# A change to a kernel

A Trainium2 kernel in raw Bass. Each change is traced through the code before it is run; then its result is given, and at the end why.

## The inputs

From the reference program:

~~~python
kernel_name = 'mk_sandwich_d1_jaxref_r4_61a4e9'
~~~

The reference program's inputs, by name, type and shape:

~~~text
L0_attn_x: float32 [8, 512, 256]
L0_attn_W_in: float32 [256, 1024]
L0_attn_b_in: float32 [1024]
L0_attn_conv_w: float32 [512, 1, 4]
L0_attn_conv_b: float32 [512]
L0_attn_W_bc: float32 [512, 1024]
L0_attn_b_bc: float32 [1024]
L0_attn_log_decay: float32 [512]
L0_attn_W_out: float32 [512, 256]
L0_attn_b_out: float32 [256]
L0_ffn_attention_mask: float32 [4, 1, 1024, 1024]
L0_ffn_position_ids: int32 [4, 1024]
L0_ffn_router_w: float32 [256, 1]
L0_ffn_router_b: float32 [1]
L0_ffn_wq: float32 [256, 256]
L0_ffn_wk: float32 [256, 256]
L0_ffn_wv: float32 [256, 256]
L0_ffn_wo: float32 [256, 256]
L0_ffn_w1: float32 [256, 1024]
L0_ffn_w2: float32 [1024, 256]
L0_ffn_ln1: float32 [256]
L0_ffn_ln2: float32 [256]
~~~

## The kernel

This version passes the check below. Parts that the changes do not touch are left out, as marked.

~~~python
from contextlib import ExitStack
import numpy as np
import concourse.bass as bass
from concourse import mybir
P = 128
NB, NT, D = 8, 512, 256
DI, TAPS = 512, 4
H, HD, F = 16, 16, 1024
NP_ROWS, S_TAB = 4, 1024
SLOTS = int(0.125 * NT)
KC = SLOTS - 1
TT = NT // P
KD, KI, KF = D // P, DI // P, F // P
PAIRS = NB // 2
# ... lines 15 to 25 left out
PAY = D + 20
TCW = PAY - C_COS
HALF = HD // 2
K_ID, K_TRI, K_IOTA, K_INV, K_MROW, K_OROW, K_HEAD, K_SEL = 0, 128, 640, 704, 712, 744, 776, 784
K_ALL = 785
R_BIN, R_BBC, R_CB, R_LD, R_LN1, R_LN2, R_ALL = 0, 8, 16, 20, 24, 26, 28
# ... lines 32 to 53 left out
        self.sem, self.n, self.index = sem, len(events), {e: k + 1 for k, e in enumerate(events)}
    def at(self, rep, event=None):
        return rep * self.n + (self.index[event] if event is not None else self.n)
def began(rep):
    return not isinstance(rep, int) or rep >= 0
def build(nc, x, W_in, b_in, conv_w, conv_b, W_bc, b_bc, log_decay, W_out, b_out, mask, pos, router_w,
          router_b, wq, wk, wv, wo, w1, w2, ln1, ln2, consts, out):
    ctx = ExitStack()
    with ctx:
        def sb(name, shape, dt=F32):
            return ctx.enter_context(nc.sbuf_tensor(name, [P] + list(shape), dt))
        def semaphore(name):
            return ctx.enter_context(nc.semaphore(name))
        def signal(name, events):
            return Signal(semaphore(name), events)
        WinH, WinL = sb("WinH", [KD, 2 * DI], F32R), sb("WinL", [KD, 2 * DI], F32R)
        WbcH, WbcL = sb("WbcH", [KI, 2 * DI], F32R), sb("WbcL", [KI, 2 * DI], F32R)
        WoutH, WoutL = sb("WoutH", [KI, D], F32R), sb("WoutL", [KI, D], F32R)
        Wqkv, Wo = sb("Wqkv", [KD, 3 * D]), sb("Wo", [KD, D])
        W1, W2 = sb("W1", [KD, F]), sb("W2", [KF, D])
        K = sb("K", [K_ALL])
        ident = K[:, K_ID:K_ID + P]
        cols = sb("cols", [R_ALL])
        convw = sb("convw", [KI, TAPS])
        rw, bout, rb = sb("rw", [D]), sb("bout", [D]), sb("rb", [1])
        decay, hbin, vbias = sb("decay", [KI]), sb("hbin", [KI]), sb("vbias", [KI])
        tokc = sb("tokc", [NB, TT, TCW])
        X = sb("X", [2, TT, D])
        LNH, LNL = sb("LNH", [KD, NT], F32R), sb("LNL", [KD, NT], F32R)
        U = sb("U", [2, TAPS - 1 + NT])
        V = sb("V", [2, NT])
        S = sb("S", [2, NT])
        SH, SL = sb("SH", [KI, NT], F32R), sb("SL", [KI, NT], F32R)
        G = sb("G", [KI, NT])
        Y = sb("Y", [2, NT])
        rows = Y[:, 0, 0:P]
        posi = Y[:, 0, P:2 * P].bitcast(I32)
        posf = Y[:, 0, 2 * P:3 * P]
        YH, YL = sb("YH", [KI, NT], F32R), sb("YL", [KI, NT], F32R)
        A = sb("A", [TT, D])
        HB = sb("HB", [TT, D])
        XR, junk = HB, HB[:, 0:2, :].rearrange("p i d -> p (i d)")
# ... lines 96 to 102 stand in the diff
        used = [0]
        def carve(n):
            used[0] += n
            assert used[0] <= 7168
            return big[:, used[0] - n:used[0]]
        GS, MR, HS, HN = carve(PAY), carve(NT), carve(D), carve(D)
# ... lines 109 to 121 left out
        rawbc = big[:, 2048:6144].rearrange("p (k n) -> p k n", k=KI)
        rawout = big[:, 6144:7168].rearrange("p (k n) -> p k n", k=KI)
        idx = sb("idx", [2], U32)
        bst, bmv, bve, brs, bss, bws = (sb("bst", [6]), sb("bmv", [2]), sb("bve", [1]), sb("brs", [1]),
                                        sb("bss", [1]), sb("bws", [1]))
        spare = sb("spare", [2])
        mx, rden = sb("mx", [H]), sb("rden", [H])
        bhalf = half[:, 0:1]
        ang = A[:, 0, :].rearrange("p (r f) -> p r f", f=HALF)
        trn = A[:, 1, :].rearrange("p (r f) -> p r f", f=HALF)
        red = A[:, 2, :].rearrange("p (r f) -> p r f", f=HALF)
        bank = [ctx.enter_context(nc.psum_tensor(f"bank{i}", [P, 512], F32)) for i in range(8)]
        TURN, B5, B6, B7 = bank[4], bank[5], bank[6], bank[7]
        s_k, s_vec, s_win, s_wbc, s_wout, s_wb = (semaphore(n) for n in (
            "consts_in", "vectors_in", "win_in", "wbc_in", "wout_in", "wb_in"))
        x_in, xr_in, out_stored, mask_in, scattered = (semaphore(n) for n in (
# ... lines 138 to 167 stand in the diff
                        + [f"hot{i}" for i in T4])
        bpe = signal("slots_pe", ["gather", "hnT", "maskT", "qk", "v", "mask", "qkT", "s0", "s1", "at0", "at1", "pv",
                                  "oT", "wo", "hn2T", "w1a", "w1b", "w2"])
        bact = signal("slots_act", ["gs", "hnT", "hnTT0", "hnTT1", "v00", "v01", "v10", "v11", "ms", "qT", "exp", "at0", "oT", "hn2T",
# ... lines 172 to 175 left out
        bpool = signal("slots_roots", ["h", "hn", "hn2", "f"])
        x_rows = x.rearrange("b (i p) d -> b p i d", p=P)
        out_rows = out.rearrange("b (i p) d -> b p i d", p=P)
# ... lines 179 to 193 stand in the diff
                if name in BEFORE:
                    if not first:
                        do(name, t - 1, 1 - q, k)
                elif name in NEXT:
                    if not last:
# ... lines 199 to 217 stand in the diff
            for n in range(1, 14):
                do("slots", PAIRS - 1, 0, n)
        def is_row(t, n):
# ... lines 221 to 228 stand in the diff
                sp.dma_start(rows[r:r + n, :], v.rearrange("(r p) -> r p", p=P)).then_inc(s_vec, 16)
            sp.dma_start(posi[0:16, :], pos[:, 0:NT].rearrange("b (i p) -> b i p", p=P)).then_inc(s_vec, 16)
            sp.dma_start(convw[:, :, :], conv_w.rearrange("(c p) o j -> p c (o j)", p=P)).then_inc(s_vec, 16)
            sp.dma_start(rw[:, :], router_w.rearrange("d o -> o d").to_broadcast([P, D])).then_inc(s_vec, 16)
            sp.dma_start(bout[:, :], b_out.rearrange("(o d) -> o d", o=1).to_broadcast([P, D])).then_inc(s_vec, 16)
            sp.dma_start(rb[:, :], router_b.rearrange("(o d) -> o d", o=1).to_broadcast([P, 1])).then_inc(s_vec, 16)
            sp.dma_start(rawbc, W_bc.rearrange("(k p) n -> p k n", p=P)).then_inc(s_wbc, 16)
            sp.dma_start(rawout, W_out.rearrange("(k p) n -> p k n", p=P)).then_inc(s_wout, 16)
            sp.dma_start(X[:, 1], x_rows[1]).then_inc(x_in, 16)
            for j, w in enumerate((wq, wk, wv)):
                sp.dma_start(Wqkv[:, :, j * D:(j + 1) * D], w.rearrange("(k p) n -> p k n", p=P)).then_inc(s_wb, 16)
            sp.dma_start(Wo[:, :, :], wo.rearrange("(k p) n -> p k n", p=P)).then_inc(s_wb, 16)
            sp.dma_start(W1[:, :, :], w1.rearrange("(k p) n -> p k n", p=P)).then_inc(s_wb, 16)
            sp.dma_start(W2[:, :, :], w2.rearrange("(k p) n -> p k n", p=P)).then_inc(s_wb, 16)
            def residual(t):
                if began(t - 1):
                    sp.wait_ge(ranked.sem, ranked.at(t - 1))
                sp.dma_start(XR[:, :, :], x_rows[t]).then_inc(xr_in, 16)
# ... lines 247 to 252 stand in the diff
                sp.dma_start(out_rows[t], A[:, :, :]).then_inc(out_stored, 16)
            residual(0)
# ... lines 255 to 273 left out
        def _(pe):
            def split_product(o, wh, wl, ah, al, n_k, w_cols, a_cols, done, weights_move):
                n = 0
                for k in range(n_k):
                    for w, a in ((wh, ah), (wh, al), (wl, ah)):
                        ws, as_ = w[:, k, w_cols], a[:, k, a_cols]
                        l, r = (as_, ws) if weights_move else (ws, as_)
                        mm = pe.matmul(o, l, r, start=(n == 0), stop=(n == 3 * n_k - 1))
                        n += 1
                mm.then_inc(done, 1)
            pe.wait_ge(s_k, 16)
            pe.wait_ge(s_vec, 16 * 11)
            pe.transpose(TURN[:, 0:R_ALL], rows[0:R_ALL, :], ident[0:R_ALL, 0:R_ALL]).then_inc(set_pe.sem, 1)
            pe.wait_ge(set_dve.sem, set_dve.at(0, "pos"))
# ... lines 288 to 294 stand in the diff
                        if began(t - 3):
                            pe.wait_ge(ranked.sem, ranked.at(t - 3, "tie3"))
                    if began(t - 1):
                        pe.wait_ge(ln_lo.sem, ln_lo.at(t - 1))
                else:
                    pe.wait_ge(ln_hi.sem, ln_hi.at(t, "k0"))
                    pe.wait_ge(ln_lo.sem, ln_lo.at(t, "k0"))
# ... lines 302 to 331 stand in the diff
                    split_product(bank[i // 2][:, (i % 2) * D:(i % 2 + 1) * D], WoutH, WoutL, YH, YL, KI,
                                  slice(0, D), slice(i * P, (i + 1) * P), wout.sem, True)
            def bc(t, c, j):
                if c == 0 and j == 0:
# ... lines 336 to 348 stand in the diff
                    pe.wait_ge(ssm.sem, ssm.at(t, f"c{c - 2}"))
                m = 4 * j + c
                split_product(bank[b][:, :], WbcH, WbcL, SH, SL, KI, slice(m * P, (m + 1) * P),
                              slice(0, NT), wbc.sem, False)
            def spread(t, q):
                pe.wait_ge(post.sem, post.at(t, "wb"))
# ... lines 355 to 364 left out
                pe.wait_ge(x1_out.sem, x1_out.at(r * 2 + 1, "x1"))
# ... lines 366 to 372 left out
                pe.wait_ge(bdve.sem, bdve.at(r, "hn"))
# ... lines 374 to 456 left out
                mm.then_inc(bpe.sem, 1)
            B = [b1, b2, b3, b4, b5, b6, b7, b8, b9, b10, b11, b12]
# ... lines 459 to 466 stand in the diff
                    bc(t, k, "bc".index(name))
                elif name == "spread":
                    spread(t, q)
                elif name == "slots" and k <= len(B):
                    B[k - 1](t)
            run_all(pe, do)
        @block.scalar
# ... lines 474 to 491 stand in the diff
                    act.wait_ge(win.sem, win.at(t - 1))
                act.copy(LNH[:, k, :], TURN[:, :]).then_inc(ln_hi.sem, 1)
            def u(t, c):
# ... lines 495 to 530 stand in the diff
                if c >= 2:
                    act.wait_ge(y_lo.sem, y_lo.at(t, f"{c - 2}"))
                else:
                    if began(t - 1):
                        act.wait_ge(y_lo.sem, y_lo.at(t - 1, f"{c + 2}"))
                act.activation(Y[:, c % 2, :], bank[2 * (c % 2)][:, :], ACT.Identity,
                               bias=cols[:, R_BBC + c:R_BBC + c + 1]).then_inc(b_out_.sem, 1)
            def yhi(t, c):
# ... lines 539 to 573 left out
            def b8(r):
                act.wait_ge(bpe.sem, bpe.at(r, "hn2T"))
                act.copy(HT, B6[:, 0:D].rearrange("p (k n) -> p k n", k=KD)).then_inc(bact.sem, 1)
            def b9(r):
                for g in range(2):
                    act.wait_ge(bpe.sem, bpe.at(r, "w1a" if g == 0 else "w1b"))
                    act.activation(GE[:, 4 * g:4 * g + 4, :], bank[6 + g][:, :].rearrange("p (h n) -> p h n", h=4),
                                   ACT.Gelu_apprx_tanh).then_inc(bact.sem, 1)
            AT_STEP = {1: b1, 2: b2, 3: b3, 4: b4, 5: b5, 6: b6, 8: b7, 10: b8, 11: b9}
            def do(name, t, q, k):
# ... lines 584 to 596 stand in the diff
                    yhi(t, k)
                elif name == "slots" and k in AT_STEP:
                    AT_STEP[k](t)
# ... lines 600 to 610 stand in the diff
                pool.tensor_tensor(YL[:, c, :], Y[:, c % 2, :], YH[:, c, :].bitcast(F32), ALU.subtract).then_inc(y_lo.sem, 1)
            def post_a(t, q):
                if q == 0 and not is_row(t, 0):
                    if began((t // 2 if isinstance(t, int) else pair[0]) - 1):
                        pool.wait_ge(bpe.sem, bpe.at((t // 2 if isinstance(t, int) else pair[0]) - 1, "mask"))
                if is_row(t, 0):
# ... lines 617 to 629 stand in the diff
                pool.wait_ge(bdve.sem, bdve.at(r, event))
                pool.tensor_tensor(brs[:, :], bve[:, :], bhalf, ALU.pow).then_inc(bpool.sem, 1)
# ... lines 632 to 636 left out
            def b13(r):
# ... lines 638 to 640 left out
                pool.tensor_tensor(spare[:, 1:2], bhalf, bhalf, ALU.mult)
                pool.indirect_dma_start(out_flat, bass.IndirectOffsetOnAxis(ap=idx[:, 1:2], axis=0),
# ... lines 643 to 651 stand in the diff
                elif name == "post_a":
                    post_a(t, q)
# ... lines 654 to 662 stand in the diff
                    if k == 1:
                        pair[0] = t + 1
                        b1(t)
                    elif k == 9:
                        broot(t, "ss2ve")
                    elif k == 13:
                        b13(t)
            pool.wait_ge(set_dve.sem, set_dve.at(0, "half"))
            run_all(pool, do)
        @block.vector
        def _(dve):
            n_set = [0]
            def setup(ins):
                n_set[0] += 1
                ins.then_inc(set_dve.sem, 1)
                dve.wait_ge(set_dve.sem, n_set[0])
# ... lines 679 to 707 stand in the diff
                pb = tpos[:, :].unsqueeze(2).to_broadcast([P, NB * TT, HALF])
                fb = K[:, K_INV:K_INV + HALF].unsqueeze(1).to_broadcast([P, NB * TT, HALF])
                setup(dve.tensor_tensor(ang, pb, fb, ALU.mult))
                for shift, dst in ((0.25, red), (0.0, ang)):
# ... lines 712 to 714 left out
                    src = ang
                    for part in (PI_A, PI_B, PI_C, PI_D):
                        setup(dve.scalar_tensor_tensor(dst, trn, -part, src, ALU.mult, ALU.add))
                        src = dst
# ... lines 719 to 734 left out
            def statistics(which, sig, t, tag, src, eps, name):
                for i in T4:
                    dve.bn_stats(stats[:, which, i, :], src(i)).then_inc(sig.sem, 1)
                dve.wait_ge(sig.sem, sig.at(t, f"{tag[0]}3"))
                carry()
                for i in T4:
# ... lines 741 to 755 stand in the diff
            def convolve(t, c):
                for j in range(TAPS - 1):
                    if j == 0:
                        dve.wait_ge(u_out.sem, u_out.at(t, f"v{c}"))
                    else:
# ... lines 761 to 770 stand in the diff
                                       ALU.mult, ALU.add).then_inc(ssm.sem, 1)
            def c_and_gate(t, c):
                dve.wait_ge(wbc.sem, wbc.at(t, f"c{c}"))
                dve.wait_ge(ssm.sem, ssm.at(t, f"scan{c}"))
                dve.scalar_tensor_tensor(Y[:, c % 2, :], bank[2 * (c % 2) + 1][:, :],
                                         cols[:, R_BBC + KI + c:R_BBC + KI + c + 1], Y[:, c % 2, :],
                                         ALU.add, ALU.mult).then_inc(ssm.sem, 1)
                dve.wait_ge(g_out.sem, g_out.at(t, f"g{c}"))
# ... lines 779 to 781 left out
            def post_a(t):
                if is_row(t, 0):
                    dve.wait_ge(set_act.sem, set_act.at(0, "cos"))
                if began(t - 1):
                    dve.wait_ge(out_stored, (t - 1) * 16 + 16)
                for i in T4:
                    if i % 2 == 0:
                        dve.wait_ge(wout.sem, wout.at(t, f"{i + 1}"))
                    dve.tensor_tensor(A[:, i, :], bank[i // 2][:, (i % 2) * D:(i % 2 + 1) * D], bout[:, :],
# ... lines 791 to 819 stand in the diff
                    dve.tensor_scalar(junk[:, :], TURN[:, :], w(i), None, ALU.is_ge, ALU.add,
                                      accum_out=nge[:, i:i + 1]).then_inc(ranked.sem, 1)
                    dve.wait_ge(ranked.sem, ranked.at(t, f"nge{i}"))
                    n = NT - P * i
                    dve.scalar_tensor_tensor(junk[:, 0:n], TURN[:, P * i:NT], w(i), K[:, K_TRI:K_TRI + n],
                                             ALU.is_equal, ALU.mult, accum_out=tie[:, i:i + 1]).then_inc(ranked.sem, 1)
                dve.wait_ge(ranked.sem, ranked.at(t, "tie3"))
                dve.tensor_tensor(rank[:, :], nge[:, :], tie[:, :], ALU.subtract).then_inc(ranked.sem, 1)
                dve.tensor_scalar(pay[:, q, :, C_UNSEL], nge[:, :], float(KC), None, ALU.is_gt).then_inc(ranked.sem, 1)
                dve.wait_ge(ranked.sem, ranked.at(t, "rank"))
# ... lines 830 to 832 left out
            def link(ins, r, event):
                ins.then_inc(bdve.sem, 1)
                dve.wait_ge(bdve.sem, bdve.at(r, event))
            def b1(r):
# ... lines 837 to 839 left out
                dve.wait_ge(bdve.sem, bdve.at(r, "st"))
                carry()
                link(dve.bn_aggr(bmv[:, :], bst[:, :]), r, "ag")
# ... lines 843 to 849 stand in the diff
                link(dve.tensor_scalar(bve[:, :], bss[:, :], 1.0 / D, 1e-6, ALU.mult, ALU.add), r, ss + "ve")
                dve.wait_ge(bpool.sem, bpool.at(r, hn))
                link(dve.tensor_scalar(HN, src, brs[:, 0:1], None, ALU.mult), r, hn)
# ... lines 853 to 913 left out
            def b13(r):
                dve.wait_ge(bpool.sem, bpool.at(r, "f"))
                link(dve.tensor_scalar(FS, FS, bmv[:, 0:1], brs[:, 0:1], ALU.subtract, ALU.mult), r, "fn")
                dve.tensor_tensor(OS, FS, GS[:, 0:D], ALU.add).then_inc(bdve.sem, 1)
# ... lines 918 to 951 stand in the diff
                    AT_STEP[k](t)
            run_all(dve, do)
# ... lines 954 to 969 left out
~~~

## The check

Each version is built for the chip and then run in the instruction-level simulator with its race detector on. The run must end, and the outputs must be finite and agree with the reference within bounds. A version can fail by a data race, a semaphore race, a deadlock, NaN or inf, wrong values, a read of memory that it has not written, or a refusal by the build. The simulator fills memory that was never written with NaN and refuses most reads of bytes that still belong to an earlier tile.

## Change 1, to the kernel above

~~~diff
--- before.py
+++ after.py
@@ -96,7 +96,8 @@
         pay = sb("pay", [2, TT, PAY])
         onehot = sb("onehot", [2, TT, SLOTS])
         tpos = sb("tpos", [NB * TT])
-        stats, mv, ve, rs = sb("stats", [4, TT, 6]), sb("mv", [4, TT, 2]), sb("ve", [4, TT]), sb("rs", [4, TT])
+        stats, mv, ve, rs = sb("stats", [3, TT, 6]), sb("mv", [3, TT, 2]), sb("ve", [4, TT]), sb("rs", [4, TT])
+        neg, negr = sb("neg", [3, TT]), sb("negr", [3, TT])
         half = sb("half", [TT])
         nge, tie, rank = sb("nge", [TT]), sb("tie", [TT]), sb("rank", [TT])
         big = sb("big", [7168])
@@ -138,30 +139,31 @@
             "x_in", "xr_in", "out_stored", "mask_in", "scattered"))
         set_pe = signal("set_pe", ["vectors", "positions"])
         set_act = signal("set_act", ["win", "edecay", "hbin", "wbc", "wout", "sin", "cos"])
-        set_dve = signal("set_dve", ["half", "pos", "cols", "pad", "win", "ed1", "decay", "vb1", "vbias", "wbc", "wout",
-                                     "tokpos", "rows"] + [f"ang{i}" for i in range(17)]
+        set_pool = signal("set_pool", ["wbc"])
+        set_dve = signal("set_dve", ["half", "pos", "cols", "tokpos", "win", "pad", "vb1", "vbias", "ed1", "decay",
+                                     "wout", "rows"] + [f"ang{i}" for i in range(17)]
                          + ["ln1a", "ln1b", "ln2a", "ln2b", "zero", "one0", "one1", "sczero"])
         T4, C4 = range(TT), range(KI)
-        pre = signal("norm_x", [f"{k}{i}" for k in ("st", "ag") for i in T4] + ["ve"] + [f"ln{i}" for i in T4])
-        roots = signal("roots", ["x"])
-        roots_post = signal("roots_post", ["a", "x1", "h"])
+        pre = signal("norm_x", [f"{k}{i}" for k in ("st", "ag") for i in T4] + ["ve", "neg"])
+        roots = signal("roots", ["x", "mx"])
+        x_norm = signal("x_norm", [f"{i}" for i in T4])
+        roots_post = signal("roots_post", ["a", "ma", "x1", "mx1", "h"])
         turned = signal("turned", ["t0", "t1"])
         ln_hi, ln_lo = signal("ln_hi", ["k0", "k1"]), signal("ln_lo", ["k0", "k1"])
-        win = signal("win", [f"u{c}" for c in C4] + [f"g{c}" for c in C4])
+        win = signal("win", [f"{k}{c}" for c in C4 for k in "ug"])
         u_out = signal("u_out", [f"{k}{c}" for c in C4 for k in "uv"])
         g_out = signal("g_out", [f"g{c}" for c in C4])
         conv = signal("conv", [f"{c}{j}" for c in C4 for j in range(TAPS - 1)])
-        tanh_v, silu = signal("tanh_v", [f"{c}" for c in C4]), signal("silu", [f"{c}" for c in C4])
-        s_hi, s_lo = signal("s_hi", [f"{c}" for c in C4]), signal("s_lo", [f"{c}" for c in C4])
+        s_hi, s_lo = signal("s_hi", [f"{k}{c}" for c in C4 for k in ("", "r")]), signal("s_lo", [f"{c}" for c in C4])
         wbc = signal("wbc", [f"{k}{c}" for c in C4 for k in "bc"])
         b_out_ = signal("b_out", [f"{c}" for c in C4])
         ssm = signal("ssm", [f"{k}{c}" for c in C4 for k in ("scan", "c", "y")])
         y_hi, y_lo = signal("y_hi", [f"{c}" for c in C4]), signal("y_lo", [f"{c}" for c in C4])
         wout = signal("wout", [f"{i}" for i in T4])
-        post = signal("post", [f"a{i}" for i in T4] + [f"{k}{i}" for k in ("as", "aa") for i in T4] + ["ave"]
-                      + [f"n{i}" for i in T4] + [f"{k}{i}" for k in ("xs", "xg") for i in T4] + ["xve"]
-                      + [f"h{i}" for i in T4] + [f"w{i}" for i in T4] + ["wb"]
-                      + [f"{k}{i}" for k in ("hs", "hg") for i in T4] + ["hve"] + [f"z{i}" for i in T4])
+        post = signal("post", [f"a{i}" for i in T4] + [f"{k}{i}" for k in ("as", "aa") for i in T4] + ["ave", "aneg"]
+                      + [f"{k}{i}" for k in ("xs", "xg") for i in T4] + ["xve", "xneg"] + ["v1", "v2", "hve"]
+                      + [f"w{i}" for i in T4] + ["wb"])
+        scaled = signal("scaled", [f"{k}{i}" for k in "nhz" for i in T4])
         x1_out = signal("x1_out", ["tokc", "x1", "out"])
         wrow = signal("wrow", [f"{i}" for i in T4])
         ranked = signal("ranked", [f"{k}{i}" for i in T4 for k in ("nge", "tie")] + ["rank", "unsel"]
@@ -179,15 +181,17 @@
         mask_rows = mask.rearrange("b o s (h c) -> (b o s h) c", c=NT)
         out_flat = out.rearrange("b n d -> (b n) d")
         block = ctx.enter_context(nc.Block())
-        ROW = [("into", 0), ("into", 1), ("tanh", 0), ("into", 2), ("hi", 0), ("tanh", 1), ("into", 3), ("hi", 1),
-               ("tanh", 2), ("into", 4), ("hi", 2), ("tanh", 3), ("into", 5), ("hi", 3), ("into", 6), ("into", 7),
-               ("pre", 0), ("out_of", 0), ("post_a", 0), ("b", 0), ("c", 0), ("turn", 0), ("post_n", 0), ("b", 1),
-               ("yhi", 0), ("c", 1), ("turn", 1), ("post_x", 0), ("b", 2), ("yhi", 1), ("c", 2), ("post_h", 0),
-               ("b", 3), ("yhi", 2), ("spread", 0), ("c", 3), ("yhi", 3), ("post_z", 0), ("rank", 0)]
-        SLOT_STEPS = {("into", 0): (1,), ("into", 4): (2,), ("into", 6): (3,), ("out_of", 0): (4,), ("b", 0): (5,),
+        ROW = [("u", 0), ("g", 0), ("u", 1), ("g", 1), ("silu", 0), ("u", 2), ("g", 2), ("silu", 1), ("pre_s", 0),
+               ("u", 3), ("g", 3), ("silu", 2), ("out_of", 0), ("silu", 3), ("pre_n", 0), ("post_a", 0),
+               ("b", 0), ("c", 0), ("turn", 0), ("post_n", 0), ("b", 1), ("yhi", 0), ("c", 1), ("turn", 1),
+               ("post_x", 0), ("b", 2), ("yhi", 1), ("c", 2), ("post_h", 0), ("b", 3), ("yhi", 2), ("post_z", 0),
+               ("c", 3), ("yhi", 3), ("spread", 0), ("rank", 0)]
+        GATHER_AFTER = ("rank", 0)
+        SLOT_STEPS = {("u", 1): (2,), ("g", 2): (3,), ("out_of", 0): (4,), ("b", 0): (5,),
                       ("b", 1): (6,), ("c", 1): (7,), ("b", 2): (8,), ("c", 2): (9,), ("b", 3): (10,),
                       ("c", 3): (11,), ("rank", 0): (12, 13)}
-        NEXT, BEFORE = ("pre", "turn"), ("out_of", "post_a", "post_n", "post_x", "post_h", "spread", "post_z", "rank")
+        NEXT = ("pre_s", "pre_n", "turn")
+        BEFORE = ("out_of", "post_a", "post_n", "post_x", "post_h", "post_z", "spread", "rank")
         def run_row(do, t, q, r=None, first=False, last=False):
             for step in ROW:
                 name, k = step
@@ -199,19 +203,22 @@
                         do(name, t + 1, 1 - q, k)
                 else:
                     do(name, t, q, k)
-                if r is not None:
+                if r is not None and q == 0 and step == GATHER_AFTER:
+                    do("slots", r, 0, 1)
+                if r is not None and q == 1:
                     for n in SLOT_STEPS.get(step, ()):
                         do("slots", r, 0, n)
         def run_all(eng, do):
-            do("pre", 0, 0, 0)
+            do("pre_s", 0, 0, 0)
+            do("pre_n", 0, 0, 0)
             do("turn", 0, 0, 0)
             do("turn", 0, 0, 1)
             run_row(do, 0, 0, first=True)
             run_row(do, 1, 1)
             with eng.Fori(1, PAIRS - 1) as p:
-                run_row(do, p * 2, 0)
+                run_row(do, p * 2, 0, r=p - 1)
                 run_row(do, p * 2 + 1, 1, r=p - 1)
-            run_row(do, NB - 2, 0)
+            run_row(do, NB - 2, 0, r=PAIRS - 2)
             run_row(do, NB - 1, 1, r=PAIRS - 2, last=True)
             for name in BEFORE:
                 do(name, NB - 1, 1, 0)
@@ -221,8 +228,8 @@
             return isinstance(t, int) and t == n
         @block.sync
         def _(sp):
+            sp.dma_start(K[:, :], consts).then_inc(s_k, 16)
             sp.dma_start(X[:, 0], x_rows[0]).then_inc(x_in, 16)
-            sp.dma_start(K[:, :], consts).then_inc(s_k, 16)
             sp.dma_start(rawin, W_in.rearrange("(k p) n -> p k n", p=P)).then_inc(s_win, 16)
             for v, r, n in ((b_in, R_BIN, 8), (b_bc, R_BBC, 8), (conv_b, R_CB, 4), (log_decay, R_LD, 4),
                             (ln1, R_LN1, 2), (ln2, R_LN2, 2)):
@@ -247,6 +254,7 @@
             def next_x(t, q):
                 if began(t - 2):
                     sp.wait_ge(turned.sem, turned.at(t - 2))
+                sp.wait_ge(pre.sem, pre.at(t - 1, "st0"))
                 sp.dma_start(X[:, q], x_rows[t]).then_inc(x_in, 16)
             def store(t):
                 sp.wait_ge(x1_out.sem, x1_out.at(t, "out"))
@@ -288,7 +296,7 @@
             pe.transpose(TURN[:, 32:48], posf[0:16, :], ident[0:16, 0:16]).then_inc(set_pe.sem, 1)
             def turn(t, q, k):
                 if k == 0:
-                    pe.wait_ge(pre.sem, pre.at(t))
+                    pe.wait_ge(x_norm.sem, x_norm.at(t))
                     if is_row(t, 0):
                         pe.wait_ge(set_dve.sem, set_dve.at(0, "tokpos"))
                     if not is_row(t, 1):
@@ -302,30 +310,34 @@
                 for i in T4:
                     mm = pe.transpose(TURN[:, i * P:(i + 1) * P], X[:, q, i, k * P:(k + 1) * P], ident)
                 mm.then_inc(turned.sem, 1)
-            def into(t, m):
-                if m == 0:
+            def into(t, c, j):
+                if c == 0 and j == 0:
                     pe.wait_ge(ln_hi.sem, ln_hi.at(t))
                     pe.wait_ge(ln_lo.sem, ln_lo.at(t))
                     if is_row(t, 0):
                         pe.wait_ge(set_dve.sem, set_dve.at(0, "win"))
-                c = m % 4
-                if m < 4:
-                    if c % 2 == 0:
-                        if began(t - 1):
-                            pe.wait_ge(b_out_.sem, b_out_.at(t - 1, f"{2 + c // 2}"))
-                    else:
-                        if began(t - 1):
-                            pe.wait_ge(ssm.sem, ssm.at(t - 1, f"c{2 + c // 2}"))
+                b = 2 * (c % 2) + j
+                if c < 2:
+                    if j == 0 and began(t - 1):
+                        pe.wait_ge(b_out_.sem, b_out_.at(t - 1, f"{c + 2}"))
+                    elif j == 1 and began(t - 1):
+                        pe.wait_ge(ssm.sem, ssm.at(t - 1, f"c{c + 2}"))
+                elif j == 0:
+                    pe.wait_ge(u_out.sem, u_out.at(t, f"v{c - 2}"))
                 else:
-                    pe.wait_ge(u_out.sem, u_out.at(t, f"v{c}"))
-                cols_ = slice((m * P), (m + 1) * P)
-                split_product(bank[c][:, :], WinH, WinL, LNH, LNL, KD, cols_, slice(0, NT), win.sem, False)
+                    pe.wait_ge(g_out.sem, g_out.at(t, f"g{c - 2}"))
+                m = 4 * j + c
+                split_product(bank[b][:, :], WinH, WinL, LNH, LNL, KD, slice(m * P, (m + 1) * P),
+                              slice(0, NT), win.sem, False)
             def out_of(t):
                 pe.wait_ge(y_lo.sem, y_lo.at(t))
                 for i in T4:
                     if i % 2 == 0:
                         if not is_row(t, NB - 1):
-                            pe.wait_ge(g_out.sem, g_out.at(t + 1, f"g{i // 2}"))
+                            if i == 0:
+                                pe.wait_ge(u_out.sem, u_out.at(t + 1, "v2"))
+                            else:
+                                pe.wait_ge(g_out.sem, g_out.at(t + 1, "g2"))
                         else:
                             pe.wait_ge(ssm.sem, ssm.at(t, "c3"))
                             pe.wait_ge(b_out_.sem, b_out_.at(t))
@@ -336,13 +348,15 @@
                     pe.wait_ge(s_hi.sem, s_hi.at(t))
                     pe.wait_ge(s_lo.sem, s_lo.at(t))
                     if is_row(t, 0):
-                        pe.wait_ge(set_dve.sem, set_dve.at(0, "wbc"))
+                        pe.wait_ge(set_pool.sem, set_pool.at(0, "wbc"))
                 b = 2 * (c % 2) + j
                 if c == 0 and not is_row(t, 0):
                     if began(t - 1):
                         pe.wait_ge(post.sem, post.at(t - 1, "a3" if j else "a1"))
+                elif c < 2 and j == 0:
+                    pe.wait_ge(u_out.sem, u_out.at(t, f"v{2 + c}"))
                 elif c < 2:
-                    pe.wait_ge(g_out.sem, g_out.at(t, f"g{b}"))
+                    pe.wait_ge(g_out.sem, g_out.at(t, f"g{2 + c}"))
                 elif j == 0:
                     pe.wait_ge(b_out_.sem, b_out_.at(t, f"{c - 2}"))
                 else:
@@ -459,8 +473,8 @@
             def do(name, t, q, k):
                 if name == "turn":
                     turn(t, q, k)
-                elif name == "into":
-                    into(t, k)
+                elif name in "ug":
+                    into(t, k, "ug".index(name))
                 elif name == "out_of":
                     out_of(t)
                 elif name in "bc":
@@ -474,18 +488,38 @@
         def _(act):
             act.wait_ge(s_win, 16)
             act.copy(WinH[:, :, :], rawin).then_inc(set_act.sem, 1)
-            act.wait_ge(set_dve.sem, set_dve.at(0, "cols"))
-            act.activation(decay[:, :], cols[:, R_LD:R_LD + KI], ACT.Exp).then_inc(set_act.sem, 1)
-            act.mul(hbin[:, :], cols[:, R_BIN + KI:R_BIN + 2 * KI], 0.5).then_inc(set_act.sem, 1)
-            act.wait_ge(s_wbc, 16)
-            act.mul(WbcH[:, :, :], rawbc, 0.5).then_inc(set_act.sem, 1)
-            act.wait_ge(s_wout, 16)
-            act.mul(WoutH[:, :, :], rawout, 0.5).then_inc(set_act.sem, 1)
             flat = tokc[:, :, :, :].rearrange("p b i c -> p (b i) c")
+            def setup_more():
+                act.wait_ge(set_dve.sem, set_dve.at(0, "cols"))
+                act.activation(decay[:, :], cols[:, R_LD:R_LD + KI], ACT.Exp).then_inc(set_act.sem, 1)
+                act.mul(hbin[:, :], cols[:, R_BIN + KI:R_BIN + 2 * KI], 0.5).then_inc(set_act.sem, 1)
+                act.wait_ge(s_wbc, 16)
+                act.copy(WbcH[:, :, :], rawbc).then_inc(set_act.sem, 1)
+                act.wait_ge(s_wout, 16)
+                act.mul(WoutH[:, :, :], rawout, 0.5).then_inc(set_act.sem, 1)
             def trig():
                 act.wait_ge(set_dve.sem, set_dve.at(0, "ang16"))
                 act.activation(flat[:, :, HALF:2 * HALF], ang, ACT.Sin).then_inc(set_act.sem, 1)
                 act.activation(flat[:, :, 0:HALF], red, ACT.Sin).then_inc(set_act.sem, 1)
+            def scale_tiles(which, dst, src, done):
+                for i in T4:
+                    act.activation(dst(i), src(i), ACT.Identity, bias=negr[:, which, i:i + 1],
+                                   scale=rs[:, which, i:i + 1]).then_inc(done.sem, 1)
+            def pre_n(t, q):
+                act.wait_ge(roots.sem, roots.at(t))
+                scale_tiles(0, lambda i: X[:, q, i, :], lambda i: X[:, q, i, :], x_norm)
+            def post_n(t):
+                act.wait_ge(roots_post.sem, roots_post.at(t, "ma"))
+                scale_tiles(1, lambda i: A[:, i, :], lambda i: A[:, i, :], scaled)
+            def post_h(t, q):
+                act.wait_ge(roots_post.sem, roots_post.at(t, "mx1"))
+                scale_tiles(2, lambda i: HB[:, i, :], lambda i: pay[:, q, i, 0:D], scaled)
+            def post_z(t):
+                act.wait_ge(roots_post.sem, roots_post.at(t, "h"))
+                act.wait_ge(scaled.sem, scaled.at(t, "h3"))
+                act.wait_ge(post.sem, post.at(t, "w3"))
+                for i in T4:
+                    act.activation(A[:, i, :], HB[:, i, :], ACT.Copy, scale=rs[:, 3, i:i + 1]).then_inc(scaled.sem, 1)
             def turn(t, k):
                 act.wait_ge(turned.sem, turned.at(t, f"t{k}"))
                 if began(t - 1):
@@ -495,36 +529,32 @@
                 act.wait_ge(win.sem, win.at(t, f"u{c}"))
                 if c < 2:
                     if began(t - 1):
-                        act.wait_ge(conv.sem, conv.at(t - 1, f"{c + 2}2"))
-                    if began(t - 1):
-                        act.wait_ge(silu.sem, silu.at(t - 1, f"{c + 2}"))
+                        act.wait_ge(s_hi.sem, s_hi.at(t - 1, f"r{c + 2}"))
                 else:
-                    act.wait_ge(conv.sem, conv.at(t, f"{c - 2}2"))
-                    act.wait_ge(silu.sem, silu.at(t, f"{c - 2}"))
+                    act.wait_ge(s_hi.sem, s_hi.at(t, f"r{c - 2}"))
                 if is_row(t, 0) and c == 0:
                     act.wait_ge(set_dve.sem, set_dve.at(0, "vbias"))
-                act.activation(U[:, c % 2, TAPS - 1:], bank[c][:, :], ACT.Identity,
+                act.activation(U[:, c % 2, TAPS - 1:], bank[2 * (c % 2)][:, :], ACT.Identity,
                                bias=cols[:, R_BIN + c:R_BIN + c + 1]).then_inc(u_out.sem, 1)
-                act.activation(V[:, c % 2, :], bank[c][:, :], ACT.Identity, bias=vbias[:, c:c + 1],
+                act.activation(V[:, c % 2, :], bank[2 * (c % 2)][:, :], ACT.Identity, bias=vbias[:, c:c + 1],
                                scale=convw[:, c, TAPS - 1:TAPS]).then_inc(u_out.sem, 1)
-            def tanhv(t, c):
+            def silu(t, c):
                 act.wait_ge(conv.sem, conv.at(t, f"{c}2"))
                 if c >= 2:
                     act.wait_ge(s_lo.sem, s_lo.at(t, f"{c - 2}"))
-                else:
-                    if began(t - 1):
-                        act.wait_ge(s_lo.sem, s_lo.at(t - 1, f"{c + 2}"))
-                act.activation(S[:, c % 2, :], V[:, c % 2, :], ACT.Tanh, scale=0.5).then_inc(tanh_v.sem, 1)
-            def shi(t, c):
-                act.wait_ge(silu.sem, silu.at(t, f"{c}"))
+                elif began(t - 1):
+                    act.wait_ge(s_lo.sem, s_lo.at(t - 1, f"{c + 2}"))
+                act.activation(S[:, c % 2, :], V[:, c % 2, :], ACT.Silu).then_inc(s_hi.sem, 1)
                 if began(t - 1):
                     act.wait_ge(wbc.sem, wbc.at(t - 1))
-                act.copy(SH[:, c, :], S[:, c % 2, :]).then_inc(s_hi.sem, 1)
+                act.activation(SH[:, c, :], V[:, c % 2, :], ACT.Silu).then_inc(s_hi.sem, 1)
             def gate(t, c):
                 act.wait_ge(win.sem, win.at(t, f"g{c}"))
+                if is_row(t, 0) and c == 0:
+                    act.wait_ge(set_act.sem, set_act.at(0, "hbin"))
                 if began(t - 1):
                     act.wait_ge(ssm.sem, ssm.at(t - 1, f"y{c}"))
-                act.activation(G[:, c, :], bank[c][:, :], ACT.Tanh, bias=hbin[:, c:c + 1],
+                act.activation(G[:, c, :], bank[2 * (c % 2) + 1][:, :], ACT.Tanh, bias=hbin[:, c:c + 1],
                                scale=0.5).then_inc(g_out.sem, 1)
             def bout_(t, c):
                 act.wait_ge(wbc.sem, wbc.at(t, f"b{c}"))
@@ -584,13 +614,23 @@
                 if name == "turn":
                     turn(t, k)
                     if is_row(t, 0) and k == 1:
+                        setup_more()
+                elif name == "u":
+                    u(t, k)
+                elif name == "g":
+                    gate(t, k)
+                    if is_row(t, 0) and k == 3:
                         trig()
-                elif name == "into":
-                    (u if k < 4 else gate)(t, k % 4)
-                elif name == "tanh":
-                    tanhv(t, k)
-                elif name == "hi":
-                    shi(t, k)
+                elif name == "silu":
+                    silu(t, k)
+                elif name == "pre_n":
+                    pre_n(t, q)
+                elif name == "post_n":
+                    post_n(t)
+                elif name == "post_h":
+                    post_h(t, q)
+                elif name == "post_z":
+                    post_z(t)
                 elif name == "b":
                     bout_(t, k)
                 elif name == "yhi":
@@ -600,11 +640,17 @@
             run_all(act, do)
         @block.gpsimd
         def _(pool):
-            def root(which, sig, rep, event, done):
+            def root(which, sig, rep, event, done, root_event, mean=True):
                 pool.wait_ge(sig.sem, sig.at(rep, event))
                 pool.tensor_tensor(rs[:, which, :], ve[:, which, :], half[:, :], ALU.pow).then_inc(done.sem, 1)
+                if mean:
+                    pool.wait_ge(done.sem, done.at(rep, root_event))
+                    pool.tensor_tensor(negr[:, which, :], neg[:, which, :], rs[:, which, :], ALU.mult).then_inc(done.sem, 1)
+            def setup_pool():
+                pool.wait_ge(set_act.sem, set_act.at(0, "wbc"))
+                pool.tensor_tensor(WbcL[:, :, :], rawbc, WbcH[:, :, :].bitcast(F32), ALU.subtract).then_inc(set_pool.sem, 1)
             def slo(t, c):
-                pool.wait_ge(s_hi.sem, s_hi.at(t, f"{c}"))
+                pool.wait_ge(s_hi.sem, s_hi.at(t, f"r{c}"))
                 pool.tensor_tensor(SL[:, c, :], S[:, c % 2, :], SH[:, c, :].bitcast(F32), ALU.subtract).then_inc(s_lo.sem, 1)
             def ylo(t, c):
                 pool.wait_ge(y_hi.sem, y_hi.at(t, f"{c}"))
@@ -617,13 +663,13 @@
                     pool.wait_ge(set_act.sem, set_act.at(0, "cos"))
                     pool.wait_ge(set_dve.sem, set_dve.at(0, "rows"))
                 pool.tensor_copy(pay[:, q, :, C_COS:PAY], tokc[:, t, :, :]).then_inc(x1_out.sem, 1)
-                root(1, post, t, "ave", roots_post)
+                root(1, post, t, "aneg", roots_post, "a")
             def post_n(t, q):
-                pool.wait_ge(post.sem, post.at(t, "n3"))
+                pool.wait_ge(scaled.sem, scaled.at(t, "n3"))
                 pool.wait_ge(xr_in, t * 16 + 16)
                 pool.tensor_tensor(pay[:, q, :, 0:D], A[:, :, :], XR[:, :, :], ALU.add).then_inc(x1_out.sem, 1)
             def post_z(t, q):
-                pool.wait_ge(post.sem, post.at(t, "z3"))
+                pool.wait_ge(scaled.sem, scaled.at(t, "z3"))
                 pool.tensor_tensor(A[:, :, :], A[:, :, :], pay[:, q, :, 0:D], ALU.add).then_inc(x1_out.sem, 1)
             pair = [None]
             def broot(r, event):
@@ -643,9 +689,11 @@
                                         OS, None).then_inc(scattered, 16)
                 pool.wait_ge(scattered, r * 16 + 16)
             def do(name, t, q, k):
-                if name == "pre":
-                    root(0, pre, t, "ve", roots)
-                elif name == "hi":
+                if name == "pre_s":
+                    root(0, pre, t, "neg", roots, "x")
+                elif name == "turn" and k == 1 and is_row(t, 0):
+                    setup_pool()
+                elif name == "silu":
                     slo(t, k)
                 elif name == "yhi":
                     ylo(t, k)
@@ -654,9 +702,8 @@
                 elif name == "post_n":
                     post_n(t, q)
                 elif name == "post_x":
-                    root(2, post, t, "xve", roots_post)
-                elif name == "post_h":
-                    root(3, post, t, "hve", roots_post)
+                    root(2, post, t, "xneg", roots_post, "x1")
+                    root(3, post, t, "hve", roots_post, "h", mean=False)
                 elif name == "post_z":
                     post_z(t, q)
                 elif name == "slots":
@@ -679,29 +726,26 @@
             setup(dve.memset(half[:, :], -0.5))
             dve.wait_ge(s_vec, 16 * 11)
             setup(dve.tensor_copy(posf[0:16, :], posi[0:16, :]))
-            def setup_rest():
+            def setup_first():
                 dve.wait_ge(set_pe.sem, set_pe.at(0))
                 setup(dve.tensor_copy(cols[:, :], TURN[:, 0:R_ALL]))
-                setup(dve.memset(U[:, :, 0:TAPS - 1], 0.0))
+                setup(dve.tensor_copy(tpos[:, 0:NP_ROWS * TT], TURN[:, 32:48]))
                 dve.wait_ge(set_act.sem, set_act.at(0, "win"))
                 setup(dve.tensor_tensor(WinL[:, :, :], rawin, WinH[:, :, :].bitcast(F32), ALU.subtract))
+                setup(dve.memset(U[:, :, 0:TAPS - 1], 0.0))
+                setup(dve.tensor_tensor(vbias[:, :], cols[:, R_BIN:R_BIN + KI], convw[:, :, TAPS - 1], ALU.mult))
+                setup(dve.tensor_tensor(vbias[:, :], vbias[:, :], cols[:, R_CB:R_CB + KI], ALU.add))
+            def setup_more():
                 dve.wait_ge(set_act.sem, set_act.at(0, "edecay"))
                 setup(dve.tensor_scalar(decay[:, :], decay[:, :], 1.0, None, ALU.add))
                 setup(dve.reciprocal(decay[:, :], decay[:, :]))
-                setup(dve.tensor_tensor(vbias[:, :], cols[:, R_BIN:R_BIN + KI], convw[:, :, TAPS - 1], ALU.mult))
-                setup(dve.tensor_tensor(vbias[:, :], vbias[:, :], cols[:, R_CB:R_CB + KI], ALU.add))
-                dve.wait_ge(set_act.sem, set_act.at(0, "wbc"))
-                setup(dve.scalar_tensor_tensor(WbcL[:, :, :].rearrange("p k n -> p (k n)"),
-                                               big[:, 2048:6144], 0.5,
-                                               WbcH[:, :, :].rearrange("p k n -> p (k n)").bitcast(F32),
-                                               ALU.mult, ALU.subtract))
                 dve.wait_ge(set_act.sem, set_act.at(0, "wout"))
                 setup(dve.scalar_tensor_tensor(WoutL[:, :, :].rearrange("p k n -> p (k n)"),
                                                big[:, 6144:7168], 0.5,
                                                WoutH[:, :, :].rearrange("p k n -> p (k n)").bitcast(F32),
                                                ALU.mult, ALU.subtract))
-                setup(dve.tensor_copy(tpos[:, 0:NP_ROWS * TT], TURN[:, 32:48]))
             def setup_tokens():
+                dve.wait_ge(set_pool.sem, set_pool.at(0))
                 last_row = tpos[:, (NP_ROWS - 1) * TT:NP_ROWS * TT].unsqueeze(1)
                 rest = tpos[:, NP_ROWS * TT:].rearrange("p (b i) -> p b i", i=TT)
                 setup(dve.tensor_copy(rest, last_row.to_broadcast([P, NB - NP_ROWS, TT])))
@@ -741,15 +785,10 @@
                     dve.bn_aggr(mv[:, which, i, :], stats[:, which, i, :]).then_inc(sig.sem, 1)
                 dve.wait_ge(sig.sem, sig.at(t, f"{tag[1]}3"))
                 dve.tensor_scalar(ve[:, which, :], mv[:, which, :, 1], eps, None, ALU.add).then_inc(sig.sem, 1)
-            def normalise(which, sig, dst, src):
-                for i in T4:
-                    dve.tensor_scalar(dst(i), src(i), mv[:, which, i, 0:1], rs[:, which, i:i + 1],
-                                      ALU.subtract, ALU.mult).then_inc(sig.sem, 1)
-            def norm_x(t, q):
+                dve.tensor_scalar(neg[:, which, :], mv[:, which, :, 0], -1.0, None, ALU.mult).then_inc(sig.sem, 1)
+            def pre_s(t, q):
                 dve.wait_ge(x_in, t * 16 + 16)
                 statistics(0, pre, t, ("st", "ag"), lambda i: X[:, q, i, :], 1e-5, "ve")
-                dve.wait_ge(roots.sem, roots.at(t))
-                normalise(0, pre, lambda i: X[:, q, i, :], lambda i: X[:, q, i, :])
             def turn(t, k):
                 dve.wait_ge(ln_hi.sem, ln_hi.at(t, f"k{k}"))
                 dve.tensor_tensor(LNL[:, k, :], TURN[:, :], LNH[:, k, :].bitcast(F32), ALU.subtract).then_inc(ln_lo.sem, 1)
@@ -761,10 +800,6 @@
                         dve.wait_ge(conv.sem, conv.at(t, f"{c}{j - 1}"))
                     dve.scalar_tensor_tensor(V[:, c % 2, :], U[:, c % 2, j:j + NT], convw[:, c, j:j + 1],
                                              V[:, c % 2, :], ALU.mult, ALU.add).then_inc(conv.sem, 1)
-            def silu_(t, c):
-                dve.wait_ge(tanh_v.sem, tanh_v.at(t, f"{c}"))
-                dve.scalar_tensor_tensor(S[:, c % 2, :], S[:, c % 2, :], 1.0, V[:, c % 2, :],
-                                         ALU.add, ALU.mult).then_inc(silu.sem, 1)
             def scan(t, c):
                 dve.wait_ge(b_out_.sem, b_out_.at(t, f"{c}"))
                 dve.tensor_tensor_scan(Y[:, c % 2, :], decay[:, c:c + 1].to_broadcast([P, NT]), Y[:, c % 2, :], 0.0,
@@ -791,29 +826,26 @@
                                       ALU.add).then_inc(post.sem, 1)
                 dve.wait_ge(post.sem, post.at(t, "a3"))
                 statistics(1, post, t, ("as", "aa"), lambda i: A[:, i, :], 1e-5, "ave")
-            def post_n(t):
-                dve.wait_ge(roots_post.sem, roots_post.at(t, "a"))
-                normalise(1, post, lambda i: A[:, i, :], lambda i: A[:, i, :])
             def post_x(t, q):
                 dve.wait_ge(x1_out.sem, x1_out.at(t, "x1"))
                 statistics(2, post, t, ("xs", "xg"), lambda i: pay[:, q, i, 0:D], 1e-5, "xve")
+                dve.wait_ge(roots_post.sem, roots_post.at(t, "x1"))
+                dve.tensor_tensor(ve[:, 3, :], mv[:, 2, :, 1], rs[:, 2, :], ALU.mult).then_inc(post.sem, 1)
+                dve.wait_ge(post.sem, post.at(t, "v1"))
+                dve.tensor_tensor(ve[:, 3, :], ve[:, 3, :], rs[:, 2, :], ALU.mult).then_inc(post.sem, 1)
+                dve.wait_ge(post.sem, post.at(t, "v2"))
+                dve.tensor_scalar(ve[:, 3, :], ve[:, 3, :], 1e-5, None, ALU.add).then_inc(post.sem, 1)
             def post_h(t, q):
-                dve.wait_ge(roots_post.sem, roots_post.at(t, "x1"))
-                normalise(2, post, lambda i: HB[:, i, :], lambda i: pay[:, q, i, 0:D])
-                for i in T4:
-                    dve.wait_ge(post.sem, post.at(t, f"h{i}"))
+                for i in T4:
+                    dve.wait_ge(scaled.sem, scaled.at(t, f"h{i}"))
                     dve.tensor_tensor_reduce(out=A[:, i, :], in0=HB[:, i, :], in1=rw[:, :], scale=1.0, scalar=0.0,
                                              op0=ALU.mult, op1=ALU.add, accum_out=rank[:, i:i + 1]).then_inc(post.sem, 1)
                 dve.wait_ge(post.sem, post.at(t, "w3"))
                 dve.tensor_scalar(pay[:, q, :, C_W], rank[:, :], rb[:, 0:1], None, ALU.add).then_inc(post.sem, 1)
-                statistics(3, post, t, ("hs", "hg"), lambda i: HB[:, i, :], 1e-5, "hve")
-            def post_z(t):
-                dve.wait_ge(roots_post.sem, roots_post.at(t, "h"))
-                normalise(3, post, lambda i: A[:, i, :], lambda i: HB[:, i, :])
             def rank_(t, q):
                 w = lambda i: pay[:, q, i, C_W:C_W + 1]
                 dve.wait_ge(wrow.sem, wrow.at(t))
-                dve.wait_ge(post.sem, post.at(t))
+                dve.wait_ge(scaled.sem, scaled.at(t))
                 for i in T4:
                     if i:
                         dve.wait_ge(ranked.sem, ranked.at(t, f"tie{i - 1}"))
@@ -843,7 +875,10 @@
                 link(dve.tensor_scalar(bve[:, :], bmv[:, 1:2], 1e-5, None, ALU.add), r, "ve")
                 dve.wait_ge(bpool.sem, bpool.at(r, "h"))
                 link(dve.tensor_scalar(HS, GS[:, 0:D], bmv[:, 0:1], brs[:, 0:1], ALU.subtract, ALU.mult), r, "hs")
-                rms(r, HS, "ss", "hn")
+                link(dve.tensor_scalar(bss[:, :], bmv[:, 1:2], brs[:, 0:1], brs[:, 0:1], ALU.mult, ALU.mult), r, "ss")
+                link(dve.tensor_scalar(bve[:, :], bss[:, :], 1e-6, None, ALU.add), r, "ssve")
+                dve.wait_ge(bpool.sem, bpool.at(r, "hn"))
+                link(dve.tensor_scalar(HN, HS, brs[:, 0:1], None, ALU.mult), r, "hn")
             def rms(r, src, ss, hn):
                 link(dve.tensor_tensor_reduce(out=HN, in0=src, in1=src, scale=1.0, scalar=0.0, op0=ALU.mult,
                                               op1=ALU.add, accum_out=bss[:, :]), r, ss)
@@ -918,34 +953,27 @@
             AT_STEP = {1: b1, 2: b2, 3: b3, 4: b4, 5: b5, 6: b6, 7: b7, 9: b9, 12: b12, 13: b13}
             pair = [None]
             def do(name, t, q, k):
-                if name == "pre":
+                if name == "pre_s":
+                    pre_s(t, q)
                     if is_row(t, 0):
-                        norm_x(t, q)
-                        setup_rest()
-                    else:
-                        norm_x(t, q)
+                        setup_first()
                 elif name == "turn":
                     turn(t, k)
-                    if is_row(t, 0) and k == 1:
+                elif name == "u":
+                    convolve(t, k)
+                    if is_row(t, 0) and k == 3:
+                        setup_more()
                         setup_tokens()
-                elif name == "into" and k < 4:
-                    convolve(t, k)
-                elif name == "tanh":
-                    silu_(t, k)
                 elif name == "b":
                     scan(t, k)
                 elif name == "c":
                     c_and_gate(t, k)
                 elif name == "post_a":
                     post_a(t)
-                elif name == "post_n":
-                    post_n(t)
                 elif name == "post_x":
                     post_x(t, q)
                 elif name == "post_h":
                     post_h(t, q)
-                elif name == "post_z":
-                    post_z(t)
                 elif name == "rank":
                     rank_(t, q)
                 elif name == "slots" and k in AT_STEP:
~~~

### Trace

1. The hunks, in order.
   - Buffers: `stats`, `mv` go from 4 to 3 planes; `neg`, `negr` [3,4] are new; `ve`, `rs` keep 4.
   - Signals: `set_pool`, `x_norm`, `scaled` are new; `tanh_v` and `silu` go; `set_dve`, `pre`, `roots`, `roots_post`, `win`, `s_hi`, `post` are re-listed.
   - `ROW` is reordered; slot step 1 moves to the end of the q=0 row; `run_all` passes `r` there.
   - SP: `K` loads first; `next_x` gains a wait on `st0`.
   - PE: `into` uses bank `2*(c%2)+j`; the waits of `out_of` and `bc` follow.
   - ACT: setup is split, normalisation moves here, `ACT.Silu` replaces tanh, `WbcH` loses its 0.5.
   - Pool: `root` adds a `negr` product, and `WbcL` is made here.
   - DVE: setup is split, the z statistics become algebra, `b1` drops `rms`.

2. Counts. `statistics` increments 4+4+1+1=10, and `pre` lists 10 events. On `post`, the order is a0..a3, eight, `ave`, `aneg`, eight, `xve`, `xneg`, v1, v2, `hve`, w0..w3, `wb`; DVE emits exactly that. `roots_post` gets 2+2+1=5 from Pool, in the listed order. `scaled` gets n, h, z from ACT, 12. `set_dve` runs half, pos, cols, tokpos, win, pad, vb1, vbias, ed1, decay, wout, rows, which is the order of `setup_first`, `setup_more`, `setup_tokens`. `set_act` keeps win, edecay, hbin, wbc, wout, sin, cos. Every signal has one incrementing engine, so no wait can be met by another's count.

3. Banks 0-3. In row t, u0/g0 go to 0/1, u1/g1 to 2/3, u2/g2 to 0/1, u3/g3 to 2/3. Is bank 0 free at u0(t)? Its last use was b2(t-1), read by `bout_`; the wait is `b_out_.at(t - 1, "2")`. Bank 1 has `ssm` c2, banks 2/3 have `b_out_` 3 and c3. u2 waits v0 and g2 waits g0. `out_of(t-1)` then fills banks 0 and 1; it waits v2 and g2, the last ACT readers. b0(t) and c0(t) wait a1 and a3. b1 and c1 wait v3 and g3. Row 0 has no `out_of`, and takes the v2/g2 branches. The last `out_of(7)` waits c3 and all of `b_out_`. The Trainium skill's PSUM page makes same-bank use by two engines an error; each handoff here carries a semaphore.

4. U, V, S. u(t,2) overwrites U and V of c=0. The old waits on `conv` and `silu` are gone; `s_hi` "r0" follows ACT's wait on conv "02", so both conv and the V reads are done. Writing S for c=2 waits `s_lo` 0, Pool's reader of S. SH waits `wbc.at(t-1)`. SL is written only after "r{c}", which inherits that wait. The scale agrees: S was 2·silu with 0.5·W_bc; now silu with W_bc, and `WbcL` is raw minus high.

5. X path. ACT scales X after `roots.at(t)`, which is `mx`; PE `turn` waits `x_norm.at(t)`. Can DVE overwrite `ve`/`neg` while Pool reads them, or Pool overwrite `rs[0]` while ACT reads it? Closed. X itself is reloaded only after `turned.at(t-2)`, so the extra st0 wait only delays. The SP loop is left out; x_in(t) is not needed for st0(t-1), so the printed wait makes no direct cycle.

6. Post path for row t. A is biased and measured by DVE, `aneg` frees Pool, `ma` frees ACT, n3 frees Pool's add into `pay`, x1 frees DVE. Pool's root 2 increments x1; DVE then forms `ve[3]` = var·rs·rs+1e-5, matching var/(var+eps) with mean zero. ACT `post_h` writes HB after mx1, which follows Pool's read of XR. DVE w_i waits h_i and writes A_i. ACT `post_z` waits h, h3 and w3, so neither A nor HB races. `rank_` dropped `post.at(t)`: is `wb` still ordered before its reads of C_W and rewrite of `rank`? PE `spread` waits `wb` and feeds `wrow`, which `rank_` waits on; `scaled.at(t)` covers ACT's HB reads before `junk` is written. `residual(t+1)` waits `ranked(t)`, hence also those reads.

7. Startup. DVE: pre_s(0), `setup_first`, then turns. PE's `turn` 0 waits `tokpos`, after both copies out of TURN. ACT `setup_more` needs only cols and two loads. Pool's `setup_pool` waits ACT's `wbc`; PE's bc(0,0,0) waits `set_pool`. DVE reaches `setup_tokens` after convolve(0,3) and waits `set_pool` before anything later can overwrite `big`. ACT's `trig` follows gate 3 and waits ang16; u3 was issued before it, so DVE can arrive. post_a(0), which overwrites A, waits `cos`. The pad memset and vbias precede convolve(0,0). No cycle.

8. Steady-state blocking. Pool runs silu0, silu1, pre_s(t+1), silu2, silu3, post_a. ACT's u3 needs its own r1; DVE's pre_s(t+1) needs only x_in. ACT post_n follows b0, and PE's b0 needs a1 from DVE, which precedes it. Pool's `root(3)` waits `hve`, which needs only x1 from the previous Pool root. ACT's `b2` needs y_lo 0, issued before `post_x`; `b3` needs y_lo 1, issued after it. DVE's post_h needs h_i, which ACT issues after yhi1, whose y1 DVE made earlier.

9. Slots. In row 2p, rank handles row 2p-1, so step 1 of pair p-1 has both rows; Pool sets `pair[0]` = p before tracing post_a(2p) in row 2p+1, so the wait is mask of p-1. Steps 2-4 still precede `post_a`, 5 follows b0. ACT is now held at `post_n` before its step 6; the step that makes PE's `mask` is left out, but DVE was held at the same place before. The unrolled row 6 uses r=2 and 6//2-1=2. The tail issues pair 3 steps 1..13. In `b1`, `ss`, `ssve`, `hn` keep their count, and var·rs² is the mean square of HS since its mean is zero.

10. Operands. The ScalarE page lists Silu, and takes per-partition scale and bias operands; Pool touches SBUF only. `neg` and `negr` are fully written for planes 0-2 before ACT reads; rs[3] is written by root 3 before `post_z`. Space falls by 8 floats per partition (-24-8+24).

11. Weighing. No fault followed from the printed lines. The riskiest new access is ACT's `post_z` overwriting A while DVE was using it as reduce output, closed by `act.wait_ge(post.sem, post.at(t, "w3"))`. What remains is rounding near ranking ties and the unprinted slot and SP order. The forecast is a pass.

Verdict before the run: it passes the check (chance of passing: 77 in 100).

### Result

The version passed the check.

## Why change 1 passed

A near version failed with a data race:

~~~text
RaceCondition: Single-core race (core 0)
READ(hbin) without proper synchronization with prior op WRITE(hbin) which is Activation instruction #9, but this READ is only synchronized with Activation instructions through #7.
Prior Instruction I-2097 : ACT Activation out=[dt.float32@hbin_set:[[4, 128], [1, 4]]] in=[dt.float32@cols_set+4:[[28, 128], [1, 4]], 0, 0.5, 0] func=ActivationFunctionType.Identity  update:S[set_act]++1
Current Instruction I-2107 : ACT Activation wait:S[win]>=2 out=[dt.float32@G_set:[[2048, 128], [1, 512]]] in=[dt.float32@bank1_set:[[512, 128], [1, 512]], dt.float32@hbin_set:[[4, 128], [1, 1]], 0.5, 0] func=ActivationFunctionType.Tanh  update:S[g_out]++1
~~~

From that version to this one:

~~~diff
--- before.py
+++ after.py
@@ -255,4 +255,5 @@
                 if began(t - 2):
                     sp.wait_ge(turned.sem, turned.at(t - 2))
+                sp.wait_ge(pre.sem, pre.at(t - 1, "st0"))
                 sp.dma_start(X[:, q], x_rows[t]).then_inc(x_in, 16)
             def store(t):
@@ -529,7 +530,7 @@
                 if c < 2:
                     if began(t - 1):
-                        act.wait_ge(conv.sem, conv.at(t - 1, f"{c + 2}2"))
+                        act.wait_ge(s_hi.sem, s_hi.at(t - 1, f"r{c + 2}"))
                 else:
-                    act.wait_ge(conv.sem, conv.at(t, f"{c - 2}2"))
+                    act.wait_ge(s_hi.sem, s_hi.at(t, f"r{c - 2}"))
                 if is_row(t, 0) and c == 0:
                     act.wait_ge(set_dve.sem, set_dve.at(0, "vbias"))
@@ -550,4 +551,6 @@
             def gate(t, c):
                 act.wait_ge(win.sem, win.at(t, f"g{c}"))
+                if is_row(t, 0) and c == 0:
+                    act.wait_ge(set_act.sem, set_act.at(0, "hbin"))
                 if began(t - 1):
                     act.wait_ge(ssm.sem, ssm.at(t - 1, f"y{c}"))
~~~

The weak place is `hbin`. `setup_more` writes it on ACT with `act.mul(hbin[:, :], ...)`, and `gate(0, 0)` reads it as `bias=hbin[:, c:c + 1]` on the same engine.

Before this change the order came indirectly. PE's `turn(0)` waited on `tokpos`, which DVE produced after `set_act.at(0, "wbc")`, an event later than `hbin`. The change puts `tokpos` before `edecay` and moves `WbcL` to Pool, so that chain is lost. `vbias` no longer brings any `edecay` wait either.

The passing version restores the order with `act.wait_ge(set_act.sem, set_act.at(0, "hbin"))`, for row 0 and c 0. The near version lacked it. Its message names exactly this pair: WRITE(hbin), I-2097, ACT instruction #9, against the Tanh I-2107, synchronized only through #7.

The deciding rule is the message's: program order on ACT does not order a read after a write. The Trainium skill's VectorE page agrees, with a stale ScalarE accumulator output used as the next operation's `scale`. Here other ACT instructions lie between the two, so harm on the chip is unclear and not run.

The near version also let `u` reuse V behind `conv` alone, which does not cover ACT's own Silu reads; `r{c - 2}` does. That second gap was not reported by its run.

The trace in hindsight. The forecast was right, but the trace never tested the `hbin` read. Step 7 lists ACT's setup, saying `setup_more` "needs only cols and two loads", and never reaches `set_act.at(0, "hbin")`.

Step 4 did close the V reuse with `s_hi` "r0", a real risk.

Step 5 is false in "the extra st0 wait only delays". `st0` of t-1 follows DVE's wait for `x_in` at t*16, so load t cannot add to `x_in` before that wait is met. The DMA page warns about two transfers in flight on one semaphore.

The recounts of 10 `pre` events, 5 `roots_post`, 12 `scaled` and minus 8 floats hold. Step 9 left part of the `mask` path to unprinted lines; the pass settles it for the simulator only.

To carry over. When setup work is reordered or moved to another engine, recheck each setup buffer that is written and later read on the same engine: find the wait that covered it before, and check that some wait on its own event, or on a later one, still does.
